# A change to a kernel

A Trainium2 kernel in raw Bass. Each change is traced through the code before it is run; then its result is given, and at the end why.

## The inputs

From the reference program:

~~~python
kernel_name = 'mk_gps_d1_gnn_r8_ed7cc2'
~~~

The reference program's inputs, by name, type and shape:

~~~text
x: float32 [6250, 256]
src: int32 [106250]
dst: int32 [106250]
L0_gnn_init_w1: float32 [2, 256, 128]
L0_gnn_w1: float32 [2, 128, 128]
L0_gnn_root_w1: float32 [2, 256, 128]
L0_gnn_b1: float32 [2, 128]
L0_gnn_init_w2: float32 [2, 128, 64]
L0_gnn_w2: float32 [2, 64, 64]
L0_gnn_root_w2: float32 [2, 128, 64]
L0_gnn_b2: float32 [2, 64]
L0_gnn_fc1_w: float32 [64, 128]
L0_gnn_fc1_b: float32 [128]
L0_gnn_fc2_w: float32 [128, 256]
L0_gnn_fc2_b: float32 [256]
L0_mix_wq: float32 [256, 256]
L0_mix_wk: float32 [256, 256]
L0_mix_wv: float32 [256, 256]
L0_mix_wo: float32 [256, 256]
L0_mix_bo: float32 [256]
L0_mix_ln_k_g: float32 [64]
L0_mix_ln_k_b: float32 [64]
L0_mix_ln_v_g: float32 [64]
L0_mix_ln_v_b: float32 [64]
L0_ffn_router_w1: float32 [256, 128]
L0_ffn_router_b1: float32 [128]
L0_ffn_router_w2: float32 [128, 6]
L0_ffn_router_b2: float32 [6]
L0_ffn_expert_w1: float32 [6, 256, 256]
L0_ffn_expert_b1: float32 [6, 256]
L0_ffn_expert_w2: float32 [6, 256, 256]
L0_ffn_expert_b2: float32 [6, 256]
L0_ffn_expert_w3: float32 [6, 256, 256]
L0_ffn_expert_b3: float32 [6, 256]
~~~

## The kernel

This version passes the check below. Parts that the changes do not touch are left out, as marked.

~~~python
from contextlib import ExitStack
import concourse.bass as bass
from concourse import mybir
ALU = mybir.AluOpType
ACT = mybir.ActivationFunctionType
X = mybir.AxisListType.X
F32 = mybir.dt.float32
F16 = mybir.dt.float16
I32 = mybir.dt.int32
DVE = mybir.EngineType.DVE
PE = mybir.EngineType.PE
P = 128
N = 6250
E = 106250
D = 256
TILES = -(-N // P)
NP = TILES * P
LAST = N - (TILES - 1) * P
WIN = 448
WINS = NP // WIN
# ... lines 21 to 25 left out
SUB = 7
CHUNKS = P * SUB
ROW = SUB * P
FULL = E // ROW
EMPTY = -(-E // P) + 1
BATCHES = TILES // SUB
NOWHERE = 8191
PIECES = 7
PT = TILES // PIECES
EPS = 1e-5
EXPERTS = 6
class Steps:
    def __init__(self, eng, sem, base=0):
        self.eng, self.sem, self.base, self.n = eng, sem, base, 0
    def done(self, ins):
        ins.then_inc(self.sem, 1)
        self.n += 1
    def settle(self):
        self.eng.wait_ge(self.sem, self.base + self.n)
    def then(self, ins):
        self.done(ins)
        self.settle()
def gps_layer(nc, a, out):
    def dram(name, shape, dt):
        return nc.dram_tensor(name, shape, dt, kind="Internal").ap()
    adj_d = dram("adj_d", (WINS, P, TILES * WIN), F16)
# ... lines 52 to 54 left out
    dinv_d = dram("dinv_d", (TILES, P), F32)
    xnT_d = dram("xnT_d", (P, 2 * NP), F32)
    root1_d = dram("root1_d", (P, 2 * NP), F32)
    with ExitStack() as whole:
        def sem(name):
            return whole.enter_context(nc.semaphore(name))
        def keep(name, shape, dt):
            return whole.enter_context(nc.sbuf_tensor(name, shape, dt))
        ident = keep("ident", [P, P], F32)
        dinv = keep("dinv", [P, TILES], F32)
# ... lines 65 to 68 left out
        with ExitStack() as ph:
            def sb(name, shape, dt):
                return ph.enter_context(nc.sbuf_tensor(name, shape, dt))
# ... lines 72 to 79 left out
            low = sb("low", [P, SUB], F32)
            high = sb("high", [P, SUB], F32)
# ... lines 82 to 97 left out
            with nc.Block() as block:
                @block.sync
                def _(sp):
                    sp.wait_ge(e_pad, 2)
                    for rows, flat in ((src_i, a["src"]), (dst_i, a["dst"])):
                        sp.dma_start(rows[0:FULL, :], flat[0:FULL * ROW].rearrange("(p x) -> p x", x=ROW)).then_inc(e_in, 16)
                        sp.dma_start(rows[FULL:FULL + 1, 0:E - FULL * ROW],
                                     flat[FULL * ROW:E].rearrange("(p x) -> p x", p=1)).then_inc(e_in, 16)
                    sp.wait_ge(e_low, 2)
                    sp.dma_start(chunk_lo_d[:, :], low[:, :]).then_inc(e_lowd, 16)
                    sp.dma_start(chunk_hi_d[:, :], high[:, :]).then_inc(e_lowd, 16)
                    sp.wait_ge(e_lowd, 32)
                    for to, of in ((low_b, chunk_lo_d), (high_b, chunk_hi_d)):
                        row = of.rearrange("p (o j) -> o (p j)", o=1)
                        sp.dma_start(to[:, :], row.broadcast_to([P, CHUNKS])).then_inc(e_lowb, 16)
                    sp.wait_ge(e_bnd, 1)
                    sp.dma_start(bounds_d[:, :], bounds_i[:, :]).then_inc(e_bndd, 16)
                    sp.wait_ge(e_bndd, 16)
                    sp.dma_start(bounds[:, :], bounds_d.rearrange("p (o j) -> o (p j)", o=1)[:, 0:GROUPS * 2]).then_inc(e_bndb, 16)
                    sp.wait_ge(e_bndb, 16)
                @block.gpsimd
                def _(pool):
                    nc.gpsimd.iota(g_first[:, :], [[G, SUB]], base=0, channel_multiplier=G * SUB, allow_small_or_imprecise_dtypes=True).then_inc(e_const, 1)
                    nc.gpsimd.iota(g_last[:, :], [[G, SUB]], base=G - 1, channel_multiplier=G * SUB, allow_small_or_imprecise_dtypes=True).then_inc(e_const, 1)
                    nc.gpsimd.iota(from_end[:, :], [[-1, CHUNKS]], base=EMPTY, channel_multiplier=0, allow_small_or_imprecise_dtypes=True).then_inc(e_const, 1)
                    nc.gpsimd.iota(from_start[:, :], [[1, CHUNKS]], base=1, channel_multiplier=0, allow_small_or_imprecise_dtypes=True).then_inc(e_const, 1)
                    nc.gpsimd.memset(ident[:, :], 0.0).then_inc(e_const, 1)
                    pool.wait_ge(e_const, 5)
                    nc.gpsimd.affine_select(out=ident[:, :], in_=ident[:, :], compare_op=ALU.not_equal, fill=1.0, base=0,
                                            pattern=[[-1, P]], channel_multiplier=1).then_inc(e_const, 1)
                @block.vector
                def _(dve):
# ... lines 130 to 141 left out
                    for i, (col, at) in enumerate(((key_col, 0), (key_col, 4), (lane_col, 0), (lane_col, 4))):
                        w = min(4, SUB - at)
                        dve.wait_ge(e_turn, i + 1)
                        to = col[:, :].rearrange("e (p j) -> e j p", j=SUB)[:, at:at + w, :]
# ... lines 146 to 158 left out
                def _(pe):
                    pe.wait_ge(e_const, 6)
                    pe.wait_ge(e_tab, 2)
                    for i, (rows, at) in enumerate(((key_f, 0), (key_f, 4), (lane_f, 0), (lane_f, 4))):
                        for j in range(at, min(at + 4, SUB)):
                            t = nc.tensor.transpose(turned[i][:, j - at, :], rows[:, j * P:(j + 1) * P], ident[:, :])
                        t.then_inc(e_turn, 1)
        with ExitStack() as ph:
            def sb(name, shape, dt):
                return ph.enter_context(nc.sbuf_tensor(name, shape, dt))
# ... lines 169 to 194 left out
            def group_bounds(engine, turn):
                _, v = nc.values_load_multi_w_load_instructions(
# ... lines 197 to 199 left out
            with nc.Block() as block:
                @block.gpsimd
                def _(pool):
                    nc.gpsimd.iota(iota_f[:, :], [[1, COLS]], base=0, channel_multiplier=0, allow_small_or_imprecise_dtypes=True).then_inc(b_const, 1)
                    nc.gpsimd.iota(g_base[:, :], [[COLS, GROUPS]], base=0, channel_multiplier=0, allow_small_or_imprecise_dtypes=True).then_inc(b_const, 1)
                    nc.gpsimd.memset(stage[:, 1, :, :], 0.0).then_inc(b_const, 1)
                @block.vector
                def _(dve):
# ... lines 208 to 253 left out
                def _(pe):
# ... lines 255 to 299 left out
                    with pe.Fori(0, TURNS) as t:
                        degrees(1, t * (TILES // TURNS)).then_inc(b_deg, 1)
                    pe.wait_ge(b_degout, WINS + 2)
# ... lines 303 to 306 left out
                    nc.tensor.transpose(dinvT_ps[0:TILES, :], dinv[:, :], ident[:, :]).then_inc(b_dT, 1)
                @block.scalar
                def _(act):
                    act.sem_inc(b_free, BANKS)
                    act.sem_inc(b_degout, 1)
                    def degrees_out(w):
                        act.wait_ge(b_deg, (w + 1) * TURNS)
                        nc.scalar.activation(deg_row[0:1, bass.ds(w * WIN, WIN)], deg_ps[0:1, :], ACT.Copy).then_inc(b_degout, 1)
                    act.wait_ge(b_const, 8)
                    with act.Fori(0, WINS // 2) as pair:
                        for buf in range(2):
                            w = pair * 2 + buf
                            act.wait_ge(b_stored[buf], pair * 16 + 16)
                            with act.Fori(0, TURNS) as t:
                                for u in range(GPI):
                                    g = (w * TURNS + t) * GPI + u
                                    act.wait_ge(b_used, g * 2 + (2 + RING))
                                    nc.scalar.activation(stage[:, buf, :, bass.ds((t * GPI + u) * G, G)],
                                                         group_ps[u % BANKS][:, :].rearrange("p (d h) -> p h d", d=G), ACT.Copy).then_inc(b_free, 1)
                            degrees_out(w)
                    degrees_out(WINS)
                    act.wait_ge(b_sq, 1)
                    nc.scalar.activation(dn[:, 2, :], dn[:, 1, :], ACT.Sqrt).then_inc(b_sq, 1)
                @block.sync
                def _(sp):
                    for stored in b_stored:
                        sp.sem_inc(stored, 16)
                    with sp.Fori(0, WINS // 2) as pair:
                        for buf in range(2):
                            w = pair * 2 + buf
                            row = sp.snap(w)
                            sp.wait_ge(b_free, (w + 1) * (WIN // G) + BANKS)
                            sp.dma_start(adj_d[bass.ds(row, 1), :, :].rearrange("o p x -> (o p) x"),
                                         stage[:, buf, :, :].rearrange("p h n -> p (h n)")).then_inc(b_stored[buf], 16)
                    for stored in b_stored:
                        sp.wait_ge(stored, 16 * (WINS // 2 + 1))
                    sp.wait_ge(b_dTs, 1)
                    sp.dma_start(dinv_d[:, :], dinvT[:, :]).then_inc(b_dd, 16)
# ... lines 345 to 358 stand in the diff
        def sb(name, shape, dt=F32):
            return ph.enter_context(nc.sbuf_tensor(name, shape, dt))
        x_all = split[:, :, :, :].rearrange("p j s c -> p (j s c)").bitcast(F32).rearrange("p (j f) -> p j f", f=D)
        xn = sb("xn", [P, SUB, D])
        stats = sb("stats", [P, TILES, 6])
        moments = sb("moments", [P, 2, TILES])
        var = sb("var", [P, TILES])
        inv = sb("inv", [P, TILES])
        root = sb("root", [P, TILES])
        rstd = sb("rstd", [P, TILES])
        shift = sb("shift", [P, TILES])
        tp = [ph.enter_context(nc.psum_tensor(f"n_tp{i}", [P, 2, P], F32)) for i in range(SUB)]
        n_pad, n_in, n_st, n_v, n_sq, n_xn, n_tp, n_out, n_store = (
            sem(n) for n in ("n_padded", "n_loaded", "n_stats", "n_steps", "n_roots", "n_normed", "n_turned", "n_copied", "n_stored"))
        with nc.Block() as block:
            @block.sync
            def _(sp):
                sp.wait_ge(n_pad, 1)
                sp.dma_start(x_all[:, 0:TILES - 1, :], a["x"][0:(TILES - 1) * P, :].rearrange("(j p) f -> p j f", p=P)).then_inc(n_in, 16)
                sp.dma_start(x_all[0:LAST, TILES - 1, :], a["x"][(TILES - 1) * P:N, :]).then_inc(n_in, 16)
                sp.wait_ge(n_out, TILES + SUB)
                sp.dma_start(xnT_d[:, :], xnT[:, :, :].rearrange("p k n -> p (k n)")).then_inc(n_store, 16)
                sp.wait_ge(n_store, 16)
            @block.vector
            def _(dve):
                nc.vector.memset(x_all[:, TILES - 1, :], 0.0).then_inc(n_pad, 1)
                dve.wait_ge(n_in, 32)
                with dve.Fori(0, BATCHES) as i:
                    for u in range(SUB):
                        nc.vector.bn_stats(stats[:, bass.ds(i * SUB + u, 1), :].rearrange("p o s -> p (o s)"),
                                           x_all[:, bass.ds(i * SUB + u, 1), :].rearrange("p o s -> p (o s)")).then_inc(n_st, 1)
                dve.wait_ge(n_st, TILES)
# ... lines 391 to 396 left out
                with dve.Fori(0, BATCHES) as i:
                    for u in range(SUB):
                        j = i * SUB + u
                        dve.wait_ge(n_tp, j + 1)
                        nc.vector.tensor_scalar(xn[:, u, :], x_all[:, bass.ds(j, 1), :].rearrange("p o s -> p (o s)"), rstd[:, bass.ds(j, 1)],
                                                shift[:, bass.ds(j, 1)], ALU.mult, ALU.add).then_inc(n_xn, 1)
            @block.tensor
            def _(pe):
                pe.sem_inc(n_tp, SUB)
                with pe.Fori(0, BATCHES) as i:
                    for u in range(SUB):
                        j = i * SUB + u
                        pe.wait_ge(n_xn, j + 1)
                        pe.wait_ge(n_out, j + 1)
                        nc.tensor.transpose(tp[u][:, 0, :], xn[:, u, 0:P], ident[:, :])
                        nc.tensor.transpose(tp[u][:, 1, :], xn[:, u, P:D], ident[:, :]).then_inc(n_tp, 1)
            @block.scalar
            def _(act):
                act.sem_inc(n_out, SUB)
                act.wait_ge(n_sq, 1)
                nc.scalar.activation(root[:, :], inv[:, :], ACT.Sqrt).then_inc(n_sq, 1)
                with act.Fori(0, BATCHES) as i:
                    for u in range(SUB):
                        j = i * SUB + u
                        act.wait_ge(n_tp, j + (SUB + 1))
                        nc.scalar.activation(xnT[:, :, bass.ds(j * P, P)], tp[u][:, :, :], ACT.Copy).then_inc(n_out, 1)
    with ExitStack() as ph:
        def sb(name, shape, dt=F32):
            return ph.enter_context(nc.sbuf_tensor(name, shape, dt))
# ... lines 426 to 442 left out
        kv_ps = [ph.enter_context(nc.psum_tensor(f"kv_ps{i}", [P, 2 * D], F32)) for i in range(2)]
        h_ps = [ph.enter_context(nc.psum_tensor(f"h_ps{i}", [P, D], F32)) for i in range(2)]
# ... lines 445 to 452 left out
        with nc.Block() as block:
            @block.sync
            def _(sp):
# ... lines 456 to 468 left out
                with sp.Fori(0, WINS // 2) as pair:
                    for b in range(2):
                        at = sp.snap((pair * 2 + b) * WIN)
# ... lines 472 to 476 left out
            def _(pool):
                def broad(t):
                    return t[:, :, :].rearrange("p h e -> p (h e)").unsqueeze(1).broadcast_to([P, SUB, 2 * D])
                pool.wait_ge(f_in, 16 * loads)
                with pool.Fori(0, BATCHES) as i:
                    for u in range(SUB):
                        j = i * SUB + u
                        pool.wait_ge(f_pr, j + 1)
                        nc.gpsimd.tensor_copy(xs[:, u, :, :], xnT[:, :, bass.ds(j * P, P)]).then_inc(f_xs, 1)
                    pool.wait_ge(f_v, (i + 1) * 9)
                    nc.gpsimd.tensor_tensor(kv[:, :, :], kv[:, :, :], broad(ln_g), ALU.mult).then_inc(f_p, 1)
                    pool.wait_ge(f_p, i * 2 + 1)
                    nc.gpsimd.tensor_tensor(kv[:, :, :], kv[:, :, :], broad(ln_b), ALU.add).then_inc(f_p, 1)
            @block.scalar
            def _(act):
# ... lines 492 to 522 left out
            def _(dve):
# ... lines 524 to 526 left out
                with dve.Fori(0, BATCHES) as i:
                    for u in range(SUB):
                        j = i * SUB + u
                        dve.wait_ge(f_pr, j + (SUB + 1))
                        hi = split[:, bass.ds(j, 1), 0, :].rearrange("p o c -> p (o c)")
                        lo = split[:, bass.ds(j, 1), 1, :].rearrange("p o c -> p (o c)")
# ... lines 533 to 537 left out
                    rows = kv[:, :, :].rearrange("p u (h e) -> p (u h) e", e=64)
# ... lines 539 to 553 left out
                dve.wait_ge(f_kv, BATCHES + 1)
# ... lines 555 to 561 left out
                for c in range(2):
                    dve.wait_ge(f_m, c + 3)
                    nc.vector.tensor_copy(mix[:, c, :], kv_ps[c][:, 0:D]).then_inc(f_mc, 1)
            @block.tensor
            def _(pe):
                pe.wait_ge(f_in, 16 * loads)
                pe.wait_ge(f_z, 2)
                for n in range(3):
                    for oc in range(2):
                        for kc in range(2):
                            if n < 2:
                                to = kv_ps[n][:, kc * D + oc * P:kc * D + (oc + 1) * P]
                            else:
                                to = h_ps[kc][:, oc * P:(oc + 1) * P]
# ... lines 576 to 579 left out
                pe.sem_inc(f_pr, SUB)
                pe.sem_inc(f_kv, 1)
                def products(base, count, last):
                    for u in range(count):
                        rows = LAST if last and u == count - 1 else P
# ... lines 585 to 588 left out
                def project(i):
                    for u in range(SUB):
                        j = i * SUB + u
                        pe.wait_ge(f_xs, j + 1)
                        pe.wait_ge(f_kc, j + 1)
                        pe.wait_ge(f_hf, j + 1)
                        for k in range(2):
                            nc.tensor.matmul(kv_ps[u % 2][:, :], xs[:, u, k, :], w_kvT[:, k, :], start=(k == 0), stop=(k == 1))
                        for k in range(2):
                            m = nc.tensor.matmul(h_ps[u % 2][:, :], xs[:, u, k, :], w_init[:, k, :, :].rearrange("p s g -> p (s g)"),
                                                 start=(k == 0), stop=(k == 1))
                        m.then_inc(f_pr, 1)
                with pe.Fori(0, BATCHES - 1) as i:
                    project(i)
                    pe.wait_ge(f_p, i * 2 + 2)
                    products(i, SUB, False)
                project(BATCHES - 1)
                pe.wait_ge(f_p, 2 * BATCHES)
                products(BATCHES - 1, SUB, True)
                with pe.Fori(0, WINS) as w:
                    for s in range(2):
                        pe.wait_ge(f_rc, w * 2 + (s + 1))
                        for k in range(2):
                            m = nc.tensor.matmul(r_ps[s][:, :], w_root[:, k, s, :], xnT[:, k, bass.ds(w * WIN, WIN)], start=(k == 0), stop=(k == 1))
                        m.then_inc(f_rt, 1)
                pe.wait_ge(f_mc, 4)
                for c in range(2):
                    nc.tensor.matmul(h_ps[c][:, :], bd[:, c, :], w_nat[:, 3, c, :], start=True, stop=True).then_inc(f_m, 1)
                pe.wait_ge(f_mc, 6)
                for d in range(2):
                    for c in range(2):
# ... lines 620 to 792 stand in the diff
    v.then(tt(diff, stats[:, :, 1], stats[:, :, 4], ALU.subtract))
    v.then(tt(var, stats[:, :, 2], stats[:, :, 5], ALU.add))
    v.then(tt(diff, diff, diff, ALU.mult))
    v.then(nc.vector.tensor_scalar(var, var, 1.0 / D, EPS, ALU.mult, ALU.add))
    v.then(nc.vector.scalar_tensor_tensor(var, diff, 0.25, var, ALU.mult, ALU.add))
def newton(nc, v, to, root, var):
    v.then(nc.vector.tensor_tensor(to, root, root, ALU.mult))
    v.then(nc.vector.scalar_tensor_tensor(to, to, -0.5, var, ALU.mult, ALU.mult))
    v.then(nc.vector.scalar_tensor_tensor(to, to, 1.5, root, ALU.add, ALU.mult))
def final(nc, a, out, sem, ident, mix, hidden, xnT_d):
    HB = 2
    EXP = EXPERTS
    with ExitStack() as ph:
        def sb(name, shape, dt=F32):
            return ph.enter_context(nc.sbuf_tensor(name, shape, dt))
        fc1 = sb("fc1", [P, P])
        fc1_b = sb("fc1_b", [P, 1])
        fc2 = sb("fc2", [P, D])
        bias = sb("bias", [P, 2, D])
        rw1 = sb("rw1", [P, 2, P])
        rb1 = sb("rb1", [P, 1])
# ... lines 814 to 841 left out
        w_full = [sem(f"wide_full{i}") for i in range(WIDE)]
        w_empty = [sem(f"wide_empty{i}") for i in range(WIDE)]
        s_full = [sem(f"slim_full{i}") for i in range(SLIM)]
        s_empty = [sem(f"slim_empty{i}") for i in range(SLIM)]
        l_in, l_xt, l_xT, l_pool, l_v, l_sq, l_xln, l_lg, l_ex, l_out, l_xfree, l_rw = (
            sem(n) for n in ("l_weights", "l_x_in", "l_xT_in", "l_pool", "l_steps", "l_roots", "l_normed", "l_logits", "l_exps",
# ... lines 848 to 864 left out
        def fill(pe, key, i):
            ps, full, empty, turn = bank_of(key, i)
            pe.wait_ge(empty, turn)
            return ps, full
        def take(eng, key, i):
            ps, full, empty, turn = bank_of(key, i)
            eng.wait_ge(full, turn)
            return ps, empty
        def drained(eng, key, i):
            _, _, empty, turn = bank_of(key, i)
# ... lines 875 to 877 left out
        with nc.Block() as block:
            @block.sync
            def _(sp):
# ... lines 881 to 898 left out
                def load(i, rows):
                    at = sp.snap(i * ROW) if i is not BATCHES - 1 else (BATCHES - 1) * ROW
# ... lines 901 to 905 left out
                def store(i, rows):
                    at = sp.snap(i * ROW) if i is not BATCHES - 1 else (BATCHES - 1) * ROW
# ... lines 908 to 920 left out
            def _(pool):
                nc.gpsimd.iota(iota6[:, :, :], [[0, SUB], [1, EXP]], base=-EXP, channel_multiplier=0, allow_small_or_imprecise_dtypes=True).then_inc(l_pool, 1)
            @block.scalar
            def _(act):
# ... lines 925 to 958 left out
            def _(dve):
# ... lines 960 to 967 left out
                with dve.Fori(0, BATCHES) as i:
# ... lines 969 to 979 left out
                    tt(x2[:, :, :], xt[:, :, :], bias[:, 0, :].unsqueeze(1).broadcast_to([P, SUB, D]), ALU.add).then_inc(l_xfree, 1)
                    dve.wait_ge(l_xfree, i + 2)
                    for u in range(SUB):
                        ps, empty = take(dve, ("rec", u), i)
                        tt(x2[:, u, :], x2[:, u, :], ps[:, 0:D], ALU.add).then_inc(empty, 1)
# ... lines 985 to 993 left out
                    for u in range(SUB):
                        nc.vector.tensor_scalar(xl[:, u, :], x2[:, u, :], m7[:, 3, u:u + 1], m7[:, 4, u:u + 1], ALU.mult, ALU.add).then_inc(l_xln, 1)
                    dve.wait_ge(l_xln, i * SUB + SUB)
                    ps, empty = take(dve, ("logit", 0), i)
                    tt(lg[:, :, :], ps[:, 0:SUB * EXP].rearrange("p (u e) -> p u e", e=EXP), rb2[:, :].unsqueeze(1).broadcast_to([P, SUB, EXP]), ALU.add).then_inc(empty, 1)
                    drained(dve, ("logit", 0), i)
                    v.then(red(m7[:, 5, :], lg[:, :, :], X, ALU.max))
                    tt(lg[:, :, :], lg[:, :, :], every(5), ALU.subtract).then_inc(l_lg, 1)
# ... lines 1002 to 1010 left out
                    tt(m7[:, 6, :], m7[:, 7, :], m7[:, 5, :], ALU.subtract).then_inc(l_lg, 1)
# ... lines 1012 to 1017 left out
                    tt(rw[:, :, :], one1[:, :, :], one2[:, :, :], ALU.add).then_inc(l_rw, 1)
                    dve.wait_ge(l_rw, i + 1)
                    for u in range(SUB):
                        ps, empty = take(dve, ("b3", u), i)
                        tt(x2[:, u, :], x2[:, u, :], ps[:, 0:D], ALU.add).then_inc(empty, 1)
                    for e in range(EXP):
                        for u in range(SUB):
                            drained(dve, ("b3", u) if e == 0 else ("3", e - 1, u), i)
                            ps, empty = take(dve, ("3", e, u), i)
                            nc.vector.scalar_tensor_tensor(x2[:, u, :], ps[:, 0:D], rw[:, u, e:e + 1], x2[:, u, :], ALU.mult, ALU.add).then_inc(empty, 1)
                    assert v.n == V, v.n
            @block.tensor
            def _(pe):
                pe.wait_ge(l_v, 3)
                with pe.Fori(0, BATCHES) as i:
                    mm = nc.tensor.matmul
                    def dense(n, e, weights, rows):
                        for hc in range(2):
                            for h in range(HB):
                                ps, full = fill(pe, (n, e, hc, h), i)
                                for c in range(2):
                                    if n == "2":
                                        drained(pe, ("1", e, c, h), i)
                                    m = mm(ps[:, :], weights[:, e, c, hc * P:(hc + 1) * P], rows[:, c, h * WIN:(h + 1) * WIN], start=(c == 0), stop=(c == 1))
                                m.then_inc(full, 1)
                    def last_layer(e):
                        for c in range(2):
                            for h in range(HB):
                                drained(pe, ("2", e, c, h), i)
                        for u in range(SUB):
                            ps, full = fill(pe, ("3", e, u), i)
                            for c in range(2):
                                m = mm(ps[:, 0:D], h2[:, c, u * P:(u + 1) * P], ew[2][:, e, c, :], start=(c == 0), stop=(c == 1))
# ... lines 1051 to 1057 stand in the diff
                    for u in range(SUB):
                        ps, full = fill(pe, ("rec", u), i)
                        q = slice(u * P, (u + 1) * P)
                        mm(ps[:, 0:D], dT[:, q], fc2[:, :], start=True, stop=False)
                        mm(ps[:, 0:D], xT[:, 0, q], mix[:, 0, :], start=False, stop=False)
                        mm(ps[:, 0:D], xT[:, 1, q], mix[:, 1, :], start=False, stop=True).then_inc(full, 1)
                    for u in range(SUB):
                        pe.wait_ge(l_xln, i * SUB + (u + 1))
                        ps, full = fill(pe, ("turn", u), i)
                        nc.tensor.transpose(ps[:, 0:P], xl[:, u, 0:P], ident[:, :])
                        nc.tensor.transpose(ps[:, P:D], xl[:, u, P:D], ident[:, :]).then_inc(full, 1)
                    for u in range(SUB - SLIM, SUB):
                        drained(pe, ("turn", u), i)
                    for h in range(HB):
                        ps, full = fill(pe, ("r", h), i)
                        for c in range(2):
                            m = mm(ps[:, :], rw1[:, c, :], xlT[:, c, h * WIN:(h + 1) * WIN], start=(c == 0), stop=(c == 1))
                        m.then_inc(full, 1)
                    for h in range(HB):
                        drained(pe, ("r", h), i)
                    ps, full = fill(pe, ("logit", 0), i)
                    for u in range(SUB):
                        m = mm(ps[:, u * EXP:(u + 1) * EXP], rhT[:, u * P:(u + 1) * P], rw2[:, :], start=True, stop=True)
                    m.then_inc(full, 1)
# ... lines 1082 to 1084 left out
                    for g in range(2):
                        ps, full = fill(pe, ("rwT", g), i)
                        for u in range(4 * g, min(4 * g + 4, SUB)):
                            m = nc.tensor.transpose(ps[0:EXP, (u - 4 * g) * P:(u - 4 * g + 1) * P], rw[:, u, :], ident[:, :])
                        m.then_inc(full, 1)
                    for g in range(2):
                        drained(pe, ("rwT", g), i)
                    for u in range(SUB):
                        ps, full = fill(pe, ("b3", u), i)
                        mm(ps[:, 0:D], rwT[:, u * P:(u + 1) * P], eb3[:, :], start=True, stop=True).then_inc(full, 1)
# ... lines 1095 to 1120 left out
~~~

## The check

Each version is built for the chip and then run in the instruction-level simulator with its race detector on. The run must end, and the outputs must be finite and agree with the reference within bounds. A version can fail by a data race, a semaphore race, a deadlock, NaN or inf, wrong values, a read of memory that it has not written, or a refusal by the build. The simulator fills memory that was never written with NaN and refuses most reads of bytes that still belong to an earlier tile. The race detector takes semaphore waits and drains, with what follows from them, as order. Queue order serves between TensorE's matmuls and transposes, except in the row-tile case below; on another engine it does not order a compute instruction's write after an earlier compute instruction's read, whatever the distance. It also counts as data races, when nothing orders them, two engines on one PSUM bank and 32-partition quadrant, reads included; two matmuls from different row tiles of one tiling mode into one bank and quadrant; and two Pool instructions in which different Q7 cores both read or both write the same 16 partitions, the cores being counted from each operand's start partition. A wait on an engine's compute instruction covers its earlier compute instructions. Most reads of SBUF or PSUM bytes last written under another tensor's name are refused, padding included.

## Change 1, to the kernel above

~~~diff
--- before.py
+++ after.py
@@ -345,14 +345,16 @@
                     sp.wait_ge(b_dd, 16)
         edges.close()
         rest(nc, a, out, sem, keep, ident, dinv, adj_d, dinv_d, xnT_d, root1_d)
+def words(t):
+    return t[:, :, :, :].rearrange("p j s c -> p (j s c)").bitcast(F32)
 def rest(nc, a, out, sem, keep, ident, dinv, adj_d, dinv_d, xnT_d, root1_d):
     def weights(name, shape):
         return keep(name, shape, F32)
     ready = sem("w_loaded")
     mix = keep("mix", [P, 2, D], F32)
-    hidden = keep("hidden", [P, 2, NP], F32)
-    front = ExitStack()
-    split = front.enter_context(nc.sbuf_tensor("split", [P, TILES, 2, D], F16))
+    split = keep("split", [P, TILES, 2, D], F16)
+    other = keep("other", [P, TILES, 2, D], F16)
+    hidden = words(other).rearrange("p (k n) -> p k n", k=2)
     normed = ExitStack()
     xnT = normed.enter_context(nc.sbuf_tensor("xnT", [P, 2, NP], F32))
     with ExitStack() as ph:
@@ -620,173 +622,178 @@
                         m = nc.tensor.matmul(kv_ps[d][:, 0:D], t1[:, c, d * P:(d + 1) * P], w_oT[:, c, :], start=(c == 0), stop=(c == 1))
                     m.then_inc(f_m, 1)
     normed.close()
-    dinv_b = front.enter_context(nc.sbuf_tensor("dinv_b", [P, NP], F32))
-    b_in = sem("dinv_b_in")
-    p_in = [sem(f"p_piece_in{i}") for i in range(PIECES)]
-    p_free = [sem(f"p_piece_used{i}") for i in range(PIECES)]
-    p_rin = [sem(f"p_root_in{i}") for i in range(2)]
-    p_accs = [sem(f"p_acc_read{i}") for i in range(2)]
-    p_vs = [sem(f"p_steps{i}") for i in range(2)]
-    q_st, q_pr, q_hi, q_lo = (sem(f"q_{n}") for n in ("staged", "projected", "high", "low"))
-    def propagate(name, blocks, root_tile, run, again):
-        streamed = root_tile is None
-        with ExitStack() as ph:
-            ring = ph.enter_context(nc.sbuf_tensor(f"{name}_ring", [P, PIECES, PT, WIN], F16))
-            rin = ph.enter_context(nc.sbuf_tensor(f"{name}_rin", [P, 2, 2, WIN], F32)) if streamed else None
-            tmp = ph.enter_context(nc.sbuf_tensor(f"{name}_tmp", [P, 2, WIN], F32))
-            acc = [[ph.enter_context(nc.psum_tensor(f"{name}_acc{b}{k}", [P, WIN], F32)) for k in range(blocks)] for b in range(2)]
-            p_acc, p_v = p_accs[blocks - 1], p_vs[blocks - 1]
-            windows = run * WINS
-            reads = again * WINS * blocks
-            with nc.Block() as block:
-                @block.sync
-                def _(sp):
-                    if run == 0:
-                        sp.dma_start(dinv_b[:, :], dinv_d.rearrange("h (o p) -> o (h p)", o=1).broadcast_to([P, NP])).then_inc(b_in, 16)
-                    with sp.Fori(0, WINS // 2) as pair:
+    passes(nc, a, sem, dinv, split, other, adj_d, dinv_d, root1_d)
+    final(nc, a, out, sem, ident, mix, words(split)[:, NP:2 * NP], xnT_d)
+def passes(nc, a, sem, dinv, split, other, adj_d, dinv_d, root1_d):
+    H = P // 2
+    PAIRS = WINS // 2
+    LATER = 2
+    SIDES = (split, other)
+    BLOCKS = (2, 2, 2, 1, 1, 1)
+    LAST_PASS = len(BLOCKS) - 1
+    TAKEN = (range(0, 3), range(3, SUB))
+    with ExitStack() as ph:
+        def sb(name, shape, dt=F32):
+            return ph.enter_context(nc.sbuf_tensor(name, shape, dt))
+        dinv_b = sb("dinv_b", [P, NP])
+        w_one = sb("w_one", [P, 2, P])
+        w_two0 = sb("w_two0", [P, P])
+        w_two = sb("w_two", [P, P])
+        w_rtwo = sb("w_rtwo", [P, P])
+        b_two = sb("b_two", [P, 1])
+        ring = sb("ring", [P, PIECES, PT, WIN], F16)
+        rin = sb("rin", [P, 2, 2, WIN])
+        tmp = sb("tmp", [P, 2, WIN])
+        hid = sb("hid", [P, 2, 2 * WIN])
+        acc = [[ph.enter_context(nc.psum_tensor(f"acc{b}{k}", [P, WIN], F32)) for k in range(2)] for b in range(2)]
+        PJ = 3
+        pj = [ph.enter_context(nc.psum_tensor(f"pj{i}", [P, 512], F32)) for i in range(PJ)]
+        r2 = ph.enter_context(nc.psum_tensor("r2", [P, 512], F32))
+        root_two = words(other)[:, NP:2 * NP]
+        latent = words(split)[:, NP:2 * NP]
+        c_z, c_in, c_w = sem("c_zeroed"), sem("c_loaded"), sem("c_weights")
+        b_in = sem("dinv_b_in")
+        p_in = [sem(f"p_piece_in{i}") for i in range(PIECES)]
+        p_free = [sem(f"p_piece_used{i}") for i in range(PIECES)]
+        p_rin = [sem(f"p_root_in{i}") for i in range(2)]
+        p_acc = [sem(f"p_acc_free{b}") for b in range(2)]
+        p_v, p_hid, q_pr, q_hi, q_lo, r_pr, r_cp = (
+            sem(n) for n in ("p_steps", "p_hidden", "q_projected", "q_high", "q_low", "r2_projected", "r2_copied"))
+        def half(t, buf):
+            if BLOCKS[t] == 2:
+                return SIDES[buf][:, :, :, :]
+            return SIDES[buf][:, :, :, :].rearrange("p j s c -> p (j s c)")[:, 0:TILES * D].rearrange("p (j s c) -> p j s c", j=TILES, s=2)
+        with nc.Block() as block:
+            @block.sync
+            def _(sp):
+                sp.dma_start(dinv_b[:, :], dinv_d.rearrange("h (o p) -> o (h p)", o=1).broadcast_to([P, NP])).then_inc(b_in, 16)
+                sp.dma_start(w_one[:, :, :], a["L0_gnn_w1"].rearrange("k f g -> f k g")).then_inc(c_in, 16)
+                sp.wait_ge(c_z, 1)
+                for k in range(2):
+                    q = slice(H * k, H * k + H)
+                    sp.dma_start(w_two0[:, q], a["L0_gnn_init_w2"][k]).then_inc(c_in, 16)
+                    sp.dma_start(w_rtwo[:, q], a["L0_gnn_root_w2"][k]).then_inc(c_in, 16)
+                    sp.dma_start(w_two[q, q], a["L0_gnn_w2"][k]).then_inc(c_in, 16)
+                    sp.dma_start(b_two[q, :], a["L0_gnn_b2"][k].rearrange("(g o) -> g o", o=1)).then_inc(c_in, 16)
+                for t in range(LAST_PASS + 1):
+                    with sp.Fori(0, PAIRS) as pair:
                         for b in range(2):
                             w = sp.snap(pair * 2 + b)
-                            if streamed:
+                            if BLOCKS[t] == 2:
                                 at = sp.snap(w * WIN)
-                                sp.wait_ge(p_acc, pair * 4 + (reads + 2 * b + 2))
+                                sp.wait_ge(p_acc[b], pair + (t * PAIRS + 1))
                                 sp.dma_start(rin[:, b, :, :], root1_d.rearrange("p (k n) -> p k n", k=2)[:, :, bass.ds(at, WIN)]).then_inc(p_rin[b], 16)
                             for i in range(PIECES):
-                                sp.wait_ge(p_free[i], pair * 2 + (windows + b + 1))
+                                sp.wait_ge(p_free[i], pair * 2 + (t * WINS + b + 1))
                                 sp.dma_start(ring[:, i, :, :].rearrange("p t n -> p (t n)"),
                                              adj_d[bass.ds(w, 1), :, i * PT * WIN:(i + 1) * PT * WIN].rearrange("o p x -> (o p) x")).then_inc(p_in[i], 16)
-                @block.tensor
-                def _(pe):
-                    if run == 0:
-                        for s in p_free:
-                            pe.sem_inc(s, 1)
-                    with pe.Fori(0, WINS // 2) as pair:
+            @block.scalar
+            def _(act):
+                act.sem_inc(r_cp, 1)
+                act.wait_ge(c_in, 16 * 9)
+                with act.Fori(0, PAIRS) as pair:
+                    for b in range(2):
+                        act.wait_ge(r_pr, pair * 2 + (b + 1))
+                        nc.scalar.activation(root_two[:, bass.ds((pair * 2 + b) * WIN, WIN)], r2[:, 0:WIN], ACT.Identity, bias=b_two[:, :]).then_inc(r_cp, 1)
+            @block.tensor
+            def _(pe):
+                for s in p_free + p_acc:
+                    pe.sem_inc(s, 1)
+                pe.sem_inc(q_lo, PJ)
+                pe.wait_ge(c_w, 2)
+                def project(t, pair, b):
+                    pe.wait_ge(p_hid, pair * 2 + (t * WINS + b + 1))
+                    for u in TAKEN[b]:
+                        at = slice(u * P, (u + 1) * P)
+                        ps = pj[u % PJ]
+                        pe.wait_ge(q_lo, pair * SUB + (t * TILES + u + (PJ if u == 0 else 1)))
+                        if t < 2:
+                            for k in range(2):
+                                m = nc.tensor.matmul(ps[:, k * P:(k + 1) * P], hid[:, k, at], w_one[:, k, :], start=True, stop=True)
+                        elif t == 2:
+                            for k in range(2):
+                                m = nc.tensor.matmul(ps[:, 0:P], hid[:, k, at], w_two0[:, :], start=(k == 0), stop=(k == 1))
+                        else:
+                            m = nc.tensor.matmul(ps[:, 0:P], hid[:, 0, at], w_two[:, :], start=True, stop=True)
+                        m.then_inc(q_pr, 1)
+                    if t == 2:
+                        pe.wait_ge(r_cp, pair * 2 + (b + 1))
+                        for k in range(2):
+                            m = nc.tensor.matmul(r2[:, 0:WIN], w_rtwo[:, :], hid[:, k, b * WIN:(b + 1) * WIN], start=(k == 0), stop=(k == 1))
+                        m.then_inc(r_pr, 1)
+                def window(t, pair, b, opening):
+                    src = half(t, t % 2)
+                    pe.wait_ge(p_acc[b], pair + (t * PAIRS + 1))
+                    for i in range(PIECES):
+                        if i == LATER:
+                            if b == 0 and opening and t > 0:
+                                project(t - 1, PAIRS - 1, 1)
+                            elif b == 0 and not opening and t < LAST_PASS:
+                                project(t, pair - 1, 1)
+                            elif b == 1 and t < LAST_PASS:
+                                project(t, pair, 0)
+                        if opening and b == 0 and t > 0 and i == PIECES - 1:
+                            pe.wait_ge(q_lo, PJ + t * TILES)
+                        pe.wait_ge(p_in[i], pair * 32 + 16 * (t * WINS + b + 1))
+                        for r in range(PT):
+                            h = i * PT + r
+                            for k in range(BLOCKS[t]):
+                                for part in range(2):
+                                    m = nc.tensor.matmul(acc[b][k][:, :], src[:, h, part, k * P:(k + 1) * P], ring[:, i, r, :],
+                                                         start=(h == 0 and part == 0), stop=(h == TILES - 1 and part == 1))
+                        m.then_inc(p_free[i], 1)
+                for t in range(LAST_PASS + 1):
+                    if t > 0:
+                        pe.wait_ge(q_lo, PJ + (t - 1) * TILES + (PIECES - 1) * PT)
+                    for b in range(2):
+                        window(t, 0, b, True)
+                    with pe.Fori(1, PAIRS) as pair:
                         for b in range(2):
-                            pe.wait_ge(p_acc, pair * (2 * blocks) + (reads + (b + 1) * blocks))
-                            for i in range(PIECES):
-                                pe.wait_ge(p_in[i], pair * 32 + 16 * (windows + b + 1))
-                                for t in range(PT):
-                                    h = i * PT + t
-                                    for k in range(blocks):
-                                        for part in range(2):
-                                            m = nc.tensor.matmul(acc[b][k][:, :], split[:, h, part, k * P:(k + 1) * P], ring[:, i, t, :],
-                                                                 start=(h == 0 and part == 0), stop=(h == TILES - 1 and part == 1))
-                                m.then_inc(p_free[i], 1)
-                @block.vector
-                def _(dve):
-                    if again == 0:
-                        dve.sem_inc(p_acc, 2 * blocks)
-                    dve.wait_ge(b_in, 16)
-                    with dve.Fori(0, WINS // 2) as pair:
-                        v = Steps(dve, p_v, pair * (4 * blocks) + 2 * reads)
+                            window(t, pair, b, False)
+            @block.vector
+            def _(dve):
+                nc.vector.memset(w_two[:, :], 0.0).then_inc(c_z, 1)
+                dve.wait_ge(c_in, 16 * 9)
+                nc.vector.tensor_scalar(w_two0[:, :], w_two0[:, :], 0.5, None, ALU.mult).then_inc(c_w, 1)
+                nc.vector.tensor_scalar(w_rtwo[:, :], w_rtwo[:, :], 0.5, None, ALU.mult).then_inc(c_w, 1)
+                dve.wait_ge(b_in, 16)
+                def rows(t, pair, b):
+                    to = half(t + 1, (t + 1) % 2)
+                    width = BLOCKS[t + 1] * P
+                    for u in TAKEN[b]:
+                        j = pair * SUB + u
+                        dve.wait_ge(q_pr, j + (t * TILES + 1))
+                        hi = to[:, bass.ds(j, 1), 0, 0:width].rearrange("p o c -> p (o c)")
+                        lo = to[:, bass.ds(j, 1), 1, 0:width].rearrange("p o c -> p (o c)")
+                        ps = pj[u % PJ]
+                        nc.vector.tensor_scalar(hi, ps[:, 0:width], dinv[:, bass.ds(j, 1)], None, ALU.mult).then_inc(q_hi, 1)
+                        dve.wait_ge(q_hi, j + (t * TILES + 1))
+                        nc.vector.scalar_tensor_tensor(lo, ps[:, 0:width], dinv[:, bass.ds(j, 1)], hi, ALU.mult, ALU.subtract).then_inc(q_lo, 1)
+                for t in range(LAST_PASS + 1):
+                    K = BLOCKS[t]
+                    done = 2 * WINS * sum(BLOCKS[:t])
+                    with dve.Fori(0, PAIRS) as pair:
+                        v = Steps(dve, p_v, pair * (4 * K) + done)
                         for b in range(2):
                             w = pair * 2 + b
-                            dve.wait_ge(p_free[PIECES - 1], w + (windows + 2))
-                            if streamed:
-                                dve.wait_ge(p_rin[b], pair * 16 + 16 * (again * (WINS // 2) + 1))
-                            for k in range(blocks):
-                                one = tmp[:, (b * blocks + k) % 2, :]
+                            dve.wait_ge(p_free[PIECES - 1], w + (t * WINS + 2))
+                            if K == 2:
+                                dve.wait_ge(p_rin[b], pair * 16 + 16 * (t * PAIRS + 1))
+                            elif t == 3:
+                                dve.wait_ge(r_cp, w + 2)
+                            for k in range(K):
+                                one = tmp[:, (b * K + k) % 2, :]
                                 v.then(nc.vector.tensor_tensor(one, acc[b][k][:, :], dinv_b[:, bass.ds(w * WIN, WIN)], ALU.mult))
-                                add = rin[:, b, k, :] if streamed else root_tile[:, bass.ds(w * WIN, WIN)]
+                                add = rin[:, b, k, :] if K == 2 else root_two[:, bass.ds(w * WIN, WIN)]
                                 v.then(nc.vector.tensor_tensor(one, one, add, ALU.add))
-                                nc.vector.tensor_scalar(hidden[:, k, bass.ds(w * WIN, WIN)], one, 0.0, None, ALU.max).then_inc(p_acc, 1)
-    def project(name, width, terms, run):
-        stacks = 1 + max(t[0] for t in terms)
-        with ExitStack() as ph:
-            hs = ph.enter_context(nc.sbuf_tensor(f"{name}_hs", [P, SUB, 2, P], F32))
-            ps = [ph.enter_context(nc.psum_tensor(f"{name}_ps{i}", [P, D], F32)) for i in range(SUB)]
-            tiles = run * TILES
-            with nc.Block() as block:
-                @block.gpsimd
-                def _(pool):
-                    with pool.Fori(0, BATCHES) as i:
-                        for u in range(SUB):
-                            j = i * SUB + u
-                            pool.wait_ge(q_pr, j + (tiles + 1))
-                            nc.gpsimd.tensor_copy(hs[:, u, 0:stacks, :], hidden[:, 0:stacks, bass.ds(j * P, P)]).then_inc(q_st, 1)
-                @block.tensor
-                def _(pe):
-                    if run == 0:
-                        pe.sem_inc(q_pr, SUB)
-                    with pe.Fori(0, BATCHES) as i:
-                        for u in range(SUB):
-                            j = i * SUB + u
-                            pe.wait_ge(q_st, j + (tiles + 1))
-                            pe.wait_ge(q_lo, j + (tiles + 1))
-                            for k, w, at, stop, start in terms:
-                                m = nc.tensor.matmul(ps[u][:, at:at + P], hs[:, u, k, :], w, start=start, stop=stop)
-                            m.then_inc(q_pr, 1)
-                @block.vector
-                def _(dve):
-                    if run == 0:
-                        dve.sem_inc(q_lo, SUB)
-                    with dve.Fori(0, BATCHES) as i:
-                        for u in range(SUB):
-                            j = i * SUB + u
-                            dve.wait_ge(q_pr, j + (tiles + SUB + 1))
-                            hi = split[:, bass.ds(j, 1), 0, 0:width].rearrange("p o c -> p (o c)")
-                            lo = split[:, bass.ds(j, 1), 1, 0:width].rearrange("p o c -> p (o c)")
-                            nc.vector.tensor_scalar(hi, ps[u][:, 0:width], dinv[:, bass.ds(j, 1)], None, ALU.mult).then_inc(q_hi, 1)
-                            dve.wait_ge(q_hi, j + (tiles + 1))
-                            nc.vector.scalar_tensor_tensor(lo, ps[u][:, 0:width], dinv[:, bass.ds(j, 1)], hi, ALU.mult, ALU.subtract).then_inc(q_lo, 1)
-    conv = ExitStack()
-    w_one = conv.enter_context(nc.sbuf_tensor("w_one", [P, 2, P], F32))
-    w_two0 = conv.enter_context(nc.sbuf_tensor("w_two0", [P, P], F32))
-    w_two = conv.enter_context(nc.sbuf_tensor("w_two", [P, P], F32))
-    w_rtwo = conv.enter_context(nc.sbuf_tensor("w_rtwo", [P, P], F32))
-    b_two = conv.enter_context(nc.sbuf_tensor("b_two", [P, 1], F32))
-    H = P // 2
-    c_z, c_in = sem("c_zeroed"), sem("c_loaded")
-    with nc.Block() as block:
-        @block.sync
-        def _(sp):
-            sp.dma_start(w_one[:, :, :], a["L0_gnn_w1"].rearrange("k f g -> f k g")).then_inc(c_in, 16)
-            sp.wait_ge(c_z, 1)
-            for k in range(2):
-                q = slice(H * k, H * k + H)
-                sp.dma_start(w_two0[:, q], a["L0_gnn_init_w2"][k]).then_inc(c_in, 16)
-                sp.dma_start(w_rtwo[:, q], a["L0_gnn_root_w2"][k]).then_inc(c_in, 16)
-                sp.dma_start(w_two[q, q], a["L0_gnn_w2"][k]).then_inc(c_in, 16)
-                sp.dma_start(b_two[q, :], a["L0_gnn_b2"][k].rearrange("(g o) -> g o", o=1)).then_inc(c_in, 16)
-            sp.wait_ge(c_in, 16 * 9)
-        @block.vector
-        def _(dve):
-            nc.vector.memset(w_two[:, :], 0.0).then_inc(c_z, 1)
-            dve.wait_ge(c_in, 16 * 9)
-            nc.vector.tensor_scalar(w_two0[:, :], w_two0[:, :], 0.5, None, ALU.mult).then_inc(c_z, 1)
-            nc.vector.tensor_scalar(w_rtwo[:, :], w_rtwo[:, :], 0.5, None, ALU.mult).then_inc(c_z, 1)
-            dve.wait_ge(c_z, 3)
-    propagate("a0", 2, None, 0, 0)
-    for t in (1, 2):
-        project(f"a{t}p", D, [(0, w_one[:, 0, :], 0, True, True), (1, w_one[:, 1, :], P, True, True)], t - 1)
-        propagate(f"a{t}", 2, None, t, t)
-    with nc.sbuf_tensor("root_two", [P, NP], F32) as root_two:
-        with ExitStack() as ph:
-            r2 = [ph.enter_context(nc.psum_tensor(f"r2_ps{i}", [P, WIN], F32)) for i in range(2)]
-            r_pr, r_cp = sem("r2_projected"), sem("r2_copied")
-            with nc.Block() as block:
-                @block.tensor
-                def _(pe):
-                    with pe.Fori(0, WINS // 2) as pair:
-                        for b in range(2):
-                            pe.wait_ge(r_cp, pair * 2 + (b + 1))
-                            for k in range(2):
-                                m = nc.tensor.matmul(r2[b][:, :], w_rtwo[:, :], hidden[:, k, bass.ds((pair * 2 + b) * WIN, WIN)], start=(k == 0), stop=(k == 1))
-                            m.then_inc(r_pr, 1)
-                @block.scalar
-                def _(act):
-                    act.sem_inc(r_cp, 2)
-                    with act.Fori(0, WINS // 2) as pair:
-                        for b in range(2):
-                            act.wait_ge(r_pr, pair * 2 + (b + 1))
-                            nc.scalar.activation(root_two[:, bass.ds((pair * 2 + b) * WIN, WIN)], r2[b][:, :], ACT.Identity, bias=b_two[:, :]).then_inc(r_cp, 1)
-        project("b0p", P, [(0, w_two0[:, :], 0, False, True), (1, w_two0[:, :], 0, True, False)], 2)
-        propagate("b0", 1, root_two, 3, 0)
-        for t in (1, 2):
-            project(f"b{t}p", P, [(0, w_two[:, :], 0, True, True)], 2 + t)
-            propagate(f"b{t}", 1, root_two, 3 + t, t)
-    conv.close()
-    front.close()
-    final(nc, a, out, sem, ident, mix, hidden, xnT_d)
+                                if t < LAST_PASS:
+                                    m = nc.vector.tensor_scalar(hid[:, k, b * WIN:(b + 1) * WIN], one, 0.0, None, ALU.max)
+                                else:
+                                    m = nc.vector.tensor_scalar(latent[:, bass.ds(w * WIN, WIN)], one, 0.0, None, ALU.max)
+                            m.then_inc(p_hid, 1)
+                            dve.sem_inc(p_acc[b], 1)
+                            if t < LAST_PASS:
+                                rows(t, pair, b)
 def row_moments(nc, v, twice_mean, var, diff, stats):
     tt = nc.vector.tensor_tensor
     v.then(tt(twice_mean, stats[:, :, 1], stats[:, :, 4], ALU.add))
@@ -1051,7 +1058,7 @@
                             m.then_inc(full, 1)
                     for h in range(HB):
                         ps, full = fill(pe, ("d", h), i)
-                        mm(ps[:, :], fc1[:, :], hidden[:, 0, bass.ds(i * ROW + h * WIN, WIN)], start=True, stop=True).then_inc(full, 1)
+                        mm(ps[:, :], fc1[:, :], hidden[:, bass.ds(i * ROW + h * WIN, WIN)], start=True, stop=True).then_inc(full, 1)
                     pe.wait_ge(l_xT, i * 16 + 16)
                     for h in range(HB):
                         drained(pe, ("d", h), i)
~~~

### Trace

1. Hunks, in order.
 - Hunk 1 adds `words(t)`. `split` and the new `other` become kept f16 tensors, and `hidden` is now a float32 view of `other`.
 - Hunk 2 removes `propagate`, `project` and the conv blocks, with their Pool staging. One block in `passes` replaces them: SP, ACT, PE and DVE, `acc` x4, `pj` x3, `r2`, `hid`, and semaphores `p_*`, `q_*`, `r_*`, `c_*`. `final` receives the upper half of `split`.
 - Hunk 3 indexes `hidden` in two dimensions.

2. Shapes. TILES=49, NP=6272, WINS=14, PAIRS=7. `split` is 49·2·256·2 = 50176 B, or 12544 words = 2·NP, so `rearrange("p (k n) -> p k n", k=2)` fits. A one-block `half` takes 49·256 f16 = 25088 B, exactly words 0 to NP. `root_two` and `latent` start at word NP, so neither overlaps a one-block half. `final` reads `hidden[:, bass.ds(...)]`, written as `latent` under the same name `split`.

3. SBUF in `passes`: 100352 (two sides) + 25088 + 2564 (weights) + 43904 (ring) + 7168 + 3584 + 7168 = 189828, plus `mix`, `ident` and `dinv` at 2756, gives 192584 of about 212992. The old b phases held 203336 with the same kept tensors, so this fits. In `final` the kept tensors grow by 50176 B. Its visible tensors (three expert weights of 12288, seven or so 7168 tiles, three of 3584) suggest roughly 104 KB beside 103 KB, but lines 814 to 841 are left out, so no total can be formed. This stays open as a risk.

4. PSUM: `acc` 4, `pj` 3 and `r2` 1 make 8 banks, if each tensor takes a bank. The old seven 1 KiB `ps` tensors, shared by PE and DVE on neighbouring entries, only work that way. The tensors exactly fill PSUM.

5. Does the ring balance? SP waits `p_free[i]` for pair*2+t*14+b+1. At w=0, t=0 that is 1, from PE's `sem_inc`. At t=1, w=0 it is 15 = 1+14. PE waits `p_in[i]` at 16 for the first trip and 16·84 = 1344 for the last. A refill waits for PE's use, so two DMAs never share one count in flight.

6. `acc[b]` and `rin`. PE and SP wait `p_acc[b]` >= pair+t*7+1, initially 1. DVE raises it by `dve.sem_inc(p_acc[b], 1)`, a sequencer instruction, which does not wait for engine completion according to the Trainium skill's PSUM page. Can it fire before the reads end? Both `tensor_tensor`s, which read `acc` and `rin`, go through `v.then`, whose `settle` waits. Only the `max`, reading `tmp` and writing `hid`, is unsettled, and `hid` is published by the attached `m.then_inc(p_hid, 1)`. The increment therefore follows all guarded reads.

7. `tmp` reuse. For K=2, the k=0 `max` reads slot 0 without an increment; the next write to slot 0 is in the next window, after k=1's settles, which cover earlier DVE instructions. The k=1 slot is likewise covered by the next window's k=0 settles. For K=1 the slots alternate by b, with the other window's settles between.

8. Step counts: 2K per window, 4K per pair, base `2 * WINS * sum(BLOCKS[:t])`: t=1 gives 56 = 14·4, t=4 gives 28·7 = 196 = 3·56+28. These agree.

9. `hid` columns. Window 0 supplies 0 to 447; u=0..2 read up to 383. u=3 reads 384 to 511, after window 1: `p_hid` >= pair*2+t*14+2. Who overwrites 384 to 447? The next pair's epilogue, after DVE's `rows(t, pair, 1)` has waited on those `q_pr`. For t=2 the `r2` matmuls follow the last `q_pr`, so that wait misses them. For b=0, the next write to the lower half waits on `p_free[6]` of a later window, which PE issues after the `r2` pair. For b=1 (run at piece 2 of the next window 0) the upper half is written only after a later `p_free[6]`. Both are closed by `dve.wait_ge(p_free[PIECES - 1], ...)`.

10. `pj` ring, with initial 3. At base B=pair*7+t*49, u=0 uses bank 0, last used by tile B-1, and waits B+3, meaning all B earlier tiles are drained. u=1 reuses a bank last used by B-3; needed value B+1, waited B+2. u=2: last user B-2, needed B+2, waited B+3. u=3: last user B, needed B+4, waited B+4. u=6: last user B+3, needed B+7, waited B+7. All are sufficient, and every wait asks only for tiles already projected.

11. Deadlock by order. PE: window(0,0); window(0,1) with project(0,0) at piece 2; window(1,0) with project(0,1) at piece 2. DVE: epilogue 0, rows 0..2, epilogue 1, rows 3..6. Epilogue 0 needs window 0 only; rows 0..2 need a projection inside window 1, which itself needs epilogue 0. Window(1,0) needs `p_acc[0]` = 2, given before rows 0..2. Rows 3..6 need window(1,0) piece 2. SP's pieces for that window need earlier `p_free`, and its `rin` needs only epilogue 0. No cycle forms. The middle trip pair=3 repeats this.

12. Pass boundary. At t=1 PE waits `q_lo` >= 3+0+42: tiles 0..41. Project(0,6,1) is emitted at piece 2, for tiles 45..48. Piece 6 reads tiles 42..48 after `q_lo` >= 52 = 3+49. DVE reaches those rows after epilogue(0,6,1), whose window precedes. At t=5 the wait is 3+245 = 248, and all rows have been produced.

13. Overwriting a side. `rows(t)` writes half(t+1), the side read in pass t-1. Its first `q_pr` comes from PE after every pass t-1 matmul. `root_two` in `other` is written in pass 2 after `r_pr`, also past pass 1's reads. `latent` is written in pass 5, long after pass 2 read the upper half of `split`; pass 4 read only the lower.

14. `r2`/`r_cp`. ACT seeds 1; PE waits pair*2+b+1, so the preceding copy is out. DVE in pass 3 waits w+2, the copy of window w; w=13 asks 15 = 1+14, covering passes 4 and 5. ACT and PE never share the bank unordered.

15. Weights. `c_in` counts 1+8 DMAs = 9·16; `c_w` 2 covers the scaled pair and, through DVE's wait, the loads. The `w_two` memset precedes its DMAs by `c_z`. The term lists match: `w_one` twice, `w_two0` accumulated over k, then `w_two`. Stationary operands `hid[:, k, at]` have static offsets, so losing the Pool copy leaves no dynamic weight address. DVE takes one PSUM input per instruction.

16. Expressions such as `(pair - 1) * 2` and `Fori(1, PAIRS)` are new forms; nothing printed contradicts them. Whether phase f's hidden lines use `hidden` in a form the view lacks is also left out; slicing by [:, k, n] stays valid.

17. Weighing: no ordering fault or count fault is found. The riskiest new access is the `r2` read of `hid` after the last `q_pr`, closed by the `p_free[PIECES - 1]` wait. The remaining doubt is SBUF room in `final`, whose lines are left out. The forecast is a pass.

Verdict before the run: it passes the check (chance of passing: 77 in 100).

### Result

The version passed the check. It also gave the right result on a Trainium2 chip.

## Why change 1 passed

A near version deadlocked:

~~~text
DeadlockException: Deadlock detected!
simulate(): machine quiescent with 9 timeline(s) still parked — deadlock:
  The program has branches, so an instruction said to be still to come may never run.
  Core 0: PE is stuck at I-7959 (Matmult, kernel.py:717): q_low (Sem183) is 248 and must be >= 249. Everything found on this core that adds to it has run; DVE I-9365 (TensorScalarPtr, kernel.py:771) is the last in program order.
[cut]
~~~

From that version to this one (the hunks that bear on the fault; 6 others are left out):

~~~diff
--- before.py
+++ after.py
@@ -707,5 +707,5 @@
                         at = slice(u * P, (u + 1) * P)
                         ps = pj[u % PJ]
-                        pe.wait_ge(q_lo, pair * SUB + (t * TILES + u + 1))
+                        pe.wait_ge(q_lo, pair * SUB + (t * TILES + u + (PJ if u == 0 else 1)))
                         if t < 2:
                             for k in range(2):
@@ -727,10 +727,10 @@
                     for i in range(PIECES):
                         if i == LATER:
-                            if b == 1:
+                            if b == 0 and opening and t > 0:
+                                project(t - 1, PAIRS - 1, 1)
+                            elif b == 0 and not opening and t < LAST_PASS:
+                                project(t, pair - 1, 1)
+                            elif b == 1 and t < LAST_PASS:
                                 project(t, pair, 0)
-                            elif not opening:
-                                project(t, pair - 1, 1)
-                            elif t > 0:
-                                project(t - 1, PAIRS - 1, 1)
                         if opening and b == 0 and t > 0 and i == PIECES - 1:
                             pe.wait_ge(q_lo, PJ + t * TILES)
~~~

The easiest break was the number of projections PE issues against the number DVE drains. DVE runs `rows` only under `if t < LAST_PASS:`, so `q_lo` ends at `PJ` + 5·49 = 248.

The near version guarded DVE in the same way, but on PE it projected under a bare `if b == 1:` and `elif not opening:`. In pass 5, `project(5, 0, 0)` waits for 246, 247 and 248, and these are met. `project(5, 0, 1)`, issued in the window of pair 1, starts at u = 3 and waits for 245 + 3 + 1 = 249. The message says the same: `q_low` "is 248 and must be >= 249", and every DVE increment has run. The `p_hid` wait did not stop it, because pass 5 still increments `p_hid`.

This version puts `t < LAST_PASS` on both same-pass branches. Only `project(t - 1, PAIRS - 1, 1)` remains in pass 5. Its u = 6 wait is 42 + 196 + 6 + 1 = 245, within 248.

The same diff raises the u = 0 wait from B+1 to B+3, where B counts earlier tiles. Bank 0 was last used by tile B-1, which B+1 alone does not cover. The `p_hid` wait at the top of `project` covers it all the same, since DVE drains tile B-1 before the epilogue that raises `p_hid` to that count. The change makes `q_lo` cover the bank by itself, and the message reports no fault there.

The counting rule comes from the code, the stuck wait from the message.

The trace in hindsight. Steps 10 to 12 carry the result: the `pj` waits recount to B+3, B+2, B+3, B+4 and B+7, and the boundary waits to 45, 52 and 248. Step 11 traced pass order for early pairs but did not examine whether PE stops projecting in pass 5; step 12 reached the total 248 without testing later `q_lo` waits against it. So the guard that mattered was left unnamed, and step 17 chose the `r2` read of `hid` instead, a real risk correctly closed. Step 3 on `final` rested on left-out lines and an estimate, and step 16 on unseen builder behaviour; the pass settles both, as well as the bank-per-tensor assumption of step 4 as far as this build goes.

To carry over. When stages are fused into one software pipeline, compare the last pass's producer guards with its consumer guards, and test each wait there against the final total of its semaphore.
